# A change to a kernel

A Trainium2 kernel in raw Bass. Each change is traced through the code before it is run; then its result is given, and at the end why.

## The inputs

From the reference program:

~~~python
kernel_name = 'mk_seq_preln_d1_jaxref_r4_4eb185'
~~~

The reference program's inputs, by name, type and shape:

~~~text
L0_attn_x: float32 [32, 512, 256]
L0_attn_ln_g: float32 [256]
L0_attn_ln_b: float32 [256]
L0_attn_in_proj_w: float32 [1024, 256]
L0_attn_conv_w: float32 [512, 1, 4]
L0_attn_conv_b: float32 [512]
L0_attn_x_proj_w: float32 [48, 512]
L0_attn_dt_proj_w: float32 [512, 16]
L0_attn_dt_proj_b: float32 [512]
L0_attn_A_log: float32 [512, 16]
L0_attn_D: float32 [512]
L0_attn_out_proj_w: float32 [256, 512]
L0_attn_glu_w: float32 [512, 256]
L0_attn_glu_b: float32 [512]
L0_ffn_gate_w: float32 [256, 64]
L0_ffn_shared_gate_w: float32 [256, 1]
L0_ffn_shared_gate_up_w: float32 [256, 1024]
L0_ffn_shared_down_w: float32 [512, 256]
L0_ffn_expert_gate_up_w: float32 [64, 256, 256]
L0_ffn_expert_down_w: float32 [64, 128, 256]
~~~

## The kernel

This version passes the check below. Parts that the changes do not touch are left out, as marked.

~~~python
from contextlib import ExitStack
import concourse.bass as bass
from concourse import mybir
F32 = mybir.dt.float32
BF16 = mybir.dt.bfloat16
I32 = mybir.dt.int32
ACT = mybir.ActivationFunctionType
ALU = mybir.AluOpType
AX = mybir.AxisListType
P = 128
B, L, DM = 32, 512, 256
T = B * L
NT = L // P
FM = DM // P
DI = 2 * DM
J = DI // P
N = 16
# ... lines 18 to 21 left out
IS = 512
KS = IS // P
IE = 128
ROW = DM + E
TILES = T // P
# ... lines 27 to 34 stand in the diff
        def sb(name, shape, dt=F32):
            return ctx.enter_context(nc.sbuf_tensor(name, shape, dt))
        def sem(name):
            return ctx.enter_context(nc.semaphore(name))
        ident = sb("ident", [P, P])
        onehot = sb("onehot", [P, 2 * N], BF16)
# ... lines 41 to 47 left out
        g_sb, b_sb = vecs[:, 0:2], vecs[:, 2:4]
# ... lines 49 to 54 left out
        w_out = sb("w_out", [P, J, DM])
        w_glu = sb("w_glu", [P, FM, 2 * DM])
        w_r = sb("w_r", [P, FM, E + 1])
        w_sgu = sb("w_sgu", [P, FM, 2 * IS])
        w_sd = sb("w_sd", [P, KS, DM])
        decay = sb("decay", [P, 2, J, L])
        hs = sb("hs", [P, HR, J, L])
        b_all = sb("b_all", [P, 2, L])
        c_all = sb("c_all", [P, 2, L])
        xin = sb("xin", [P, NT, DM])
        xn = sb("xn", [P, NT, DM])
        xnT = sb("xnT", [P, FM, L])
# ... lines 67 to 69 left out
        parts = [sb(f"parts{h}", [P, L], BF16) for h in range(2)]
        sz = [sb(f"sz{h}", [P, J, L]) for h in range(2)]
        dt = [sb(f"dt{h}", [P, J, L]) for h in range(2)]
        dtu = [sb(f"dtu{h}", [P, J, L]) for h in range(2)]
        stats = sb("stats", [P, 3, NT, 6])
        mv = sb("mv", [P, 3, NT, 2])
# ... lines 76 to 82 stand in the diff
        pr = sb("pr", [P, NT, E])
        rep = sb("rep", [P, NT, E])
        top = sb("top", [P, NT, TOPK])
        maskb = sb("maskb", [P, NT, E], BF16)
        small = sb("small", [P, 6, NT])
        cnt = [sb(f"cnt{h}", [E, L]) for h in range(2)]
# ... lines 89 to 95 stand in the diff
        ER = 4
        ring_in = [sb(f"ring_in{i}", [P, 1], I32) for i in range(ER)]
# ... lines 98 to 112 left out
        ps = ctx.enter_context(nc.psum_tensor("ps", [P, 8, L], F32))
        ybank = ps[:, 0:4, :]
        bcbank = ps[:, 4, :]
        prbank = ps[:, 5, :]
        pobank = ps[:, 6:8, :]
        po_tok = pobank.rearrange("p a b -> p (a b)").rearrange("p (i d) -> p i d", i=NT)
# ... lines 119 to 126 left out
        prep_full, prep_read = sem("prep_full"), sem("prep_read")
        post_full, post_read = sem("post_full"), sem("post_read")
        conv_step = sem("conv_step")
        xc_ready = sem("xc_ready")
        z_ready = sem("z_ready")
        split = sem("split")
# ... lines 133 to 139 stand in the diff
        readout_ready = sem("readout_ready")
        summed = sem("summed")
        y_read = sem("y_read")
        route = sem("route")
        exp_ready = sem("exp_ready")
        hid_ready = sem("hid_ready")
        counts_ready = sem("counts_ready")
        rows_stored, out_stored, counts_stored = sem("rows_stored"), sem("out_stored"), sem("counts_stored")
# ... lines 148 to 153 left out
        e_weights = [sem(f"e_weights{i}") for i in range(ER)]
        e_t, e_tc, e_gu, e_act, e_hid, e_o, e_res = (
            sem(n) for n in ("e_t", "e_tc", "e_gu", "e_act", "e_hid", "e_o", "e_res"))
        x_v = x.rearrange("b (i p) d -> b p i d", p=P)
        out_v = out[0:T, :].rearrange("(b i p) d -> b p i d", p=P, i=NT)
        table_v = table.rearrange("(b i p) d -> b p i d", p=P, i=NT)
# ... lines 160 to 172 stand in the diff
        def wait_apart(eng, s, value):
            eng.wait_ge(s, value)
            if not isinstance(value, int):
                eng.sem_inc(passed, 1)
        @block.sync
        def _(sp):
# ... lines 179 to 183 left out
            for dst, src in (
# ... lines 185 to 196 left out
                (w_sgu[:, :, :], sgu_w.rearrange("(f p) n -> p f n", p=P)),
                (w_sd[:, :, :], sdown_w.rearrange("(k p) n -> p k n", p=P)),
            ):
# ... lines 200 to 206 stand in the diff
                    store(b - 1, 1 - h)
            def store(q, h):
                sp.wait_ge(post_read, q * POST_USES + POST_C + 1)
# ... lines 210 to 220 stand in the diff
            sp.dma_start(ends.rearrange("(e t) -> e t", t=TILES), tile_ends[:, :]).then_inc(ends_stored, 16)
            sp.wait_ge(ends_stored, 16)
            sp.wait_ge(summed, B * N)
            sp.dma_start(big, ends.rearrange("(a n) -> a n", a=1).broadcast_to([P, E * TILES]))\
                .then_inc(ends_back, 16)
            sp.wait_ge(state_ready, B * N)
# ... lines 227 to 243 left out
        def _(pool):
# ... lines 245 to 265 left out
                      allow_small_or_imprecise_dtypes=True).then_inc(consts, 1)
            def scan_input(b, h, n):
# ... lines 268 to 274 stand in the diff
                    .then_inc(input_ready, 1)
            def scales(s, which, k):
# ... lines 277 to 287 left out
            def split_bc(p, h):
# ... lines 289 to 295 left out
                pool.tensor_tensor(parts[h][96:128, :], xd[96:128, :], parts[h][96:128, :], ALU.subtract)\
                    .then_inc(split, 1)
                pool.wait_ge(split, 4 * p + 4)
            def step_sizes(p, h):
                pool.wait_ge(soft, 2 * p + 2)
# ... lines 301 to 307 stand in the diff
                    if prep and n == 2:
# ... lines 309 to 318 stand in the diff
                        split_bc(b + 1, 1 - h)
                    if prep and n == STEP_SLOT:
                        step_sizes(b + 1, 1 - h)
            scales(ln0, 0, 0)
            scales(ln1, 1, 0)
            keep_x(0, 0)
# ... lines 325 to 330 stand in the diff
            pool.wait_ge(prep_full, B * PREP_USES)
            pool.memset(xd[:, 0:DM], 0.0).then_inc(consts, 1)
            pool.wait_ge(slot_step, 4)
            pool.wait_ge(counts_stored, 16 * B)
# ... lines 335 to 370 left out
        @block.scalar
        def _(act):
# ... lines 373 to 405 stand in the diff
                act.wait_ge(conv_step, (p + 1) * J * TAPS)
                act.activation(xc[:, :, :], xc[:, :, :], ACT.Silu).then_inc(xc_ready, 1)
                act.activation(sz[h][:, :, :], sz[h][:, :, :], ACT.Silu).then_inc(z_ready, 1)
            def read_xd(p):
                act.wait_ge(prep_full, p * PREP_USES + PREP_S + 1)
                wait(act, split, 4 * p)
                act.copy(xd[:, :], prbank).then_inc(prep_read, 1)
            def read_dt(p, h, j):
                act.wait_ge(prep_full, p * PREP_USES + PREP_D + j + 1)
                wait(act, state_ready, (p - 1) * N)
                act.activation(ab[:, j, :], prbank, ACT.Abs, bias=db_sb[:, j:j + 1])
                act.activation(dt[h][:, j, :], prbank, ACT.Relu, bias=db_sb[:, j:j + 1]).then_inc(prep_read, 1)
            def softplus(p):
                act.wait_ge(prep_read, p * PREP_USES + PREP_USES)
                act.activation(ab, ab, ACT.Exp, scale=-1.0).then_inc(soft, 1)
                act.wait_ge(soft, 2 * p + 1)
# ... lines 422 to 430 stand in the diff
                i.then_inc(post_read, 1)
            def read_x2T(q):
                act.wait_ge(post_full, q * POST_USES + POST_XT + 1)
                act.copy(x2T[:, :, :], pobank).then_inc(post_read, 1)
            def router_exp(q):
                act.wait_ge(route, q * ROUTES + 2)
                for i in range(NT):
                    act.activation(pr[:, i, :], lg[:, i, 0:E], ACT.Exp, bias=negmax[:, i:i + 1],
                                   accum_out=esum[:, i:i + 1])
                act.activation(eg.unsqueeze(2), lg[:, :, E:E + 1], ACT.Exp, scale=-1.0).then_inc(exp_ready, 1)
            def read_counts(q, h):
                act.wait_ge(post_full, q * POST_USES + POST_C + 1)
                wait(act, counts_stored, 16 * q)
                act.wait_ge(made, MADE)
                act.activation(cnt[h][:, :], pobank[0:E, 0, :], ACT.Identity, bias=cnt[1 - h][:, L - 1:L])\
                    .then_inc(post_read, 1)
# ... lines 447 to 526 stand in the diff
                    act.wait_ge(e_gu, e - 1)
                act.copy(geT[r % 2], ps[:, r % 2, 0:DM].rearrange("p (f n) -> p f n", f=FM)).then_inc(e_tc, 1)
# ... lines 529 to 536 left out
            with act.Fori(1, E // ER) as it:
                for r in range(ER):
# ... lines 539 to 558 stand in the diff
                pe.wait_ge(ln1, 3 * p + 3)
                use_prep(p, PREP_T + f)
                for i in range(NT):
                    m = pe.transpose(prbank[:, i * P:(i + 1) * P], xn[:, i, f * P:(f + 1) * P], ident[:, :])
                m.then_inc(prep_full, 1)
            def project_in(p, u, col):
                pe.wait_ge(prep_read, p * PREP_USES + PREP_T + FM)
                use_prep(p, u)
                for f in range(FM):
# ... lines 568 to 601 stand in the diff
                    for f in range(FM):
                        m = pe.transpose(po_tok[:, i, f * P:(f + 1) * P], sg[:, f, i * P:(i + 1) * P], ident[:, :])
                m.then_inc(post_full, 1)
# ... lines 605 to 618 left out
            def count(q):
                pe.wait_ge(route, q * ROUTES + MASK_STEP)
                use_post(q, POST_C)
                for i in range(NT):
                    at = (NT - 1 - i) * P
# ... lines 624 to 720 stand in the diff
                    pe.wait_ge(e_tc, e - 1)
                for f in range(FM):
                    m = pe.transpose(ps[:, r % 2, f * P:(f + 1) * P], got[r][:, f * P:(f + 1) * P], ident[:, :])
                m.then_inc(e_t, 1)
                pe.wait_ge(e_weights[r], (e // ER + 1) * 32 if isinstance(e, int) else e_turn(e, r) * 2)
# ... lines 726 to 746 left out
        def _(dve):
# ... lines 748 to 769 left out
            def moments_x(p):
                dve.wait_ge(x_loaded, 16 * p + 16)
# ... lines 772 to 778 stand in the diff
                moments(ln1, 1, p, xn)
# ... lines 780 to 782 left out
            def conv(p, j):
                dve.wait_ge(prep_read, p * PREP_USES + PREP_X + j + 1)
                if j == 0:
                    wait(dve, summed, (p - 1) * N + 1)
                dve.tensor_scalar(xc[:, j, :], xpad[:, j, 0:L], cw_sb[:, j, 0:1], cb_sb[:, j:j + 1],
                                  ALU.mult, ALU.add).then_inc(conv_step, 1)
                for k in range(1, TAPS):
                    dve.wait_ge(conv_step, (p * J + j) * TAPS + k)
                    dve.scalar_tensor_tensor(xc[:, j, :], xpad[:, j, k:k + L], cw_sb[:, j, k:k + 1], xc[:, j, :],
                                             ALU.mult, ALU.add).then_inc(conv_step, 1)
# ... lines 793 to 800 stand in the diff
                for f in range(FM):
                    i = dve.scalar_tensor_tensor(sg[:, f, :], pobank[:, f, :], gb_sb[:, f:f + 1], sg[:, f, :],
                                                 ALU.add, ALU.mult)
                i.then_inc(post_read, 1)
# ... lines 805 to 808 left out
            def moments_x1(q):
                dve.wait_ge(post_read, q * POST_USES + POST_MT + 1)
                moments(ln2, 2, q, x1)
# ... lines 812 to 820 left out
            def choose(q):
                at = [q * ROUTES + 2]
# ... lines 823 to 843 left out
                dve.tensor_tensor(rows[:, :, DM:ROW], pr[:, :, :], wide(s8, E), ALU.mult).then_inc(route, 1)
            def mul_up(q, k):
                dve.wait_ge(post_full, q * POST_USES + POST_SU + k + 1)
                if k == 0:
# ... lines 848 to 878 stand in the diff
                    dve.wait_ge(decay_ready, g + 1)
                    dve.wait_ge(input_ready, g + 1)
                    dve.tensor_tensor_scan(hs[:, n % HR].rearrange("p j l -> p (j l)"),
# ... lines 882 to 894 stand in the diff
                        if n == 1:
# ... lines 896 to 914 stand in the diff
            dve.wait_ge(slot_step, 1)
# ... lines 916 to 957 left out
                expert(e, e % ER, False)
# ... lines 959 to 977 stand in the diff
    from concourse.bass_utils import run_bass_kernel_spmd as run
# ... lines 979 to 1004 left out
~~~

## The check

Each version is built for the chip and then run in the instruction-level simulator with its race detector on. The run must end, and the outputs must be finite and agree with the reference within bounds. A version can fail by a data race, a semaphore race, a deadlock, NaN or inf, wrong values, a read of memory that it has not written, or a refusal by the build. The simulator fills memory that was never written with NaN and refuses most reads of bytes that still belong to an earlier tile. The race detector takes semaphore waits and drains, with what follows from them, as order. Queue order serves between TensorE's matmuls and transposes, except in the row-tile case below; on another engine it does not order a compute instruction's write after an earlier compute instruction's read, whatever the distance. It also counts as data races, when nothing orders them, two engines on one PSUM bank and 32-partition quadrant, reads included; two matmuls from different row tiles of one tiling mode into one bank and quadrant; and two Pool instructions in which different Q7 cores both read or both write the same 16 partitions, the cores being counted from each operand's start partition. A wait on an engine's compute instruction covers its earlier compute instructions. Most reads of SBUF or PSUM bytes last written under another tensor's name are refused, padding included.

## Change 1, to the kernel above

~~~diff
--- before.py
+++ after.py
@@ -27,8 +27,8 @@
 EPS = 1e-5
 HR = 4
 PREP_T, PREP_X, PREP_Z, PREP_S, PREP_D, PREP_USES = 0, 2, 6, 10, 11, 15
-(POST_M, POST_G, POST_V, POST_MT, POST_XT, POST_R, POST_C,
- POST_SG, POST_SU, POST_DN, POST_USES) = (0, 1, 2, 3, 4, 5, 6, 7, 9, 11, 12)
+(POST_M, POST_G, POST_V, POST_MT, POST_XT, POST_R, POST_SG, POST_C,
+ POST_SG2, POST_SU, POST_SU2, POST_DN, POST_USES) = range(13)
 def mamba_moe(nc, x, vectors, in_wT, conv_w, x_wT, dt_wT, a_log, out_wT, glu_wT, router_w, sgu_w, sdown_w, egu_w, edown_w, out, counts, table, ends):
     ctx = ExitStack()
     with ctx:
@@ -76,7 +76,7 @@
         rstd = sb("rstd", [P, 3, NT])
         minus_half = sb("minus_half", [P, NT])
         xs = [sb(f"xs{h}", [P, NT, DM]) for h in range(2)]
-        yz = sb("yz", [P, J, L])
+        hid = sb("hid", [P, J, L])
         mT = sb("mT", [P, FM, L])
         rows = sb("rows", [P, NT, ROW])
         lg = sb("lg", [P, NT, E + 1])
@@ -89,7 +89,8 @@
         tile_ends = sb("tile_ends", [E, TILES])
         ab = xpad[:, :, PAD:PAD + L]
         sg = xn[:, :, :].rearrange("p a b -> p (a b)").rearrange("p (f l) -> p f l", f=FM)
-        hid, x2T, x1 = yz, mT, xn
+        x2T, x1 = mT, xn
+        outb = mT[:, :, :].rearrange("p f l -> p (f l)")
         negmax, esum, rsum, s8, eg, gate_s = (small[:, i, :] for i in range(6))
         tau, loc = dt[0][:, 0, 0:E], dt[0][:, 0, E:2 * E]
         idx1, idx_in, idx_out = (dt[0][:, 1, i * E:(i + 1) * E].bitcast(I32) for i in range(3))
@@ -133,7 +134,8 @@
         soft = sem("soft")
         dt_ready = sem("dt_ready")
         x_summed, xs_ready = sem("x_summed"), sem("xs_ready")
-        bc_full, bc_copied = sem("bc_full"), sem("bc_copied")
+        b_full, b_copied = sem("b_full"), sem("b_copied")
+        c_full, c_copied = sem("c_full"), sem("c_copied")
         decay_ready = sem("decay_ready")
         input_ready = sem("input_ready")
         state_ready = sem("state_ready")
@@ -160,13 +162,13 @@
         counts_v = counts.rearrange("e (b l) -> b e l", l=L)
         block = ctx.enter_context(nc.Block())
         def turns(eng, turn):
-            turn(0, 0, True, False)
-            turn(1, 1, True, True)
+            turn(0, 0, True, False, False)
+            turn(1, 1, True, True, False)
             with eng.Fori(1, B // 2 - 1) as it:
-                turn(it * 2, 0, True, True)
-                turn(it * 2 + 1, 1, True, True)
-            turn(B - 2, 0, True, True)
-            turn(B - 1, 1, False, True)
+                turn(it * 2, 0, True, True, True)
+                turn(it * 2 + 1, 1, True, True, True)
+            turn(B - 2, 0, True, True, True)
+            turn(B - 1, 1, False, True, True)
         def wait(eng, s, value):
             if not (isinstance(value, int) and value <= 0):
                 eng.wait_ge(s, value)
@@ -200,7 +202,9 @@
                 sp.dma_start(dst, src).then_inc(loaded, 16)
             def at(v, q):
                 return v[q] if isinstance(q, int) else v[bass.ds(q, 1)].squeeze(0)
-            def turn(b, h, prep, post):
+            def turn(b, h, prep, post, finish):
+                if finish:
+                    store_out(b - 2)
                 if not isinstance(b, int) or b + 2 < B:
                     load_x(b + 2)
                 if post:
@@ -210,11 +214,14 @@
                 sp.dma_start(at(counts_v, q), cnt[h][:, :]).then_inc(counts_stored, 16)
                 sp.wait_ge(route, ROUTES * q + ROUTES)
                 sp.dma_start(at(table_v, q), rows[:, :, :]).then_inc(rows_stored, 16)
+            def store_out(q):
                 sp.wait_ge(post_read, q * POST_USES + POST_USES)
-                sp.dma_start(at(out_v, q), x1[:, :, :]).then_inc(out_stored, 16)
+                sp.dma_start(at(out_v, q), outb.rearrange("p (i d) -> p i d", i=NT)).then_inc(out_stored, 16)
             load_x(1)
             turns(sp, turn)
+            store_out(B - 2)
             store(B - 1, 1)
+            store_out(B - 1)
             sp.wait_ge(consts, CONSTS)
             sp.dma_start(out[T:T + CAP, :], xd[:, 0:DM]).then_inc(pad_stored, 16)
             sp.wait_ge(counts_ready, B)
@@ -268,7 +275,7 @@
                 g = b * N + n
                 if n == 0:
                     pool.wait_ge(dt_ready, 2 * b + 2)
-                pool.wait_ge(bc_copied, g * 2 + 1)
+                pool.wait_ge(b_copied, g + 1)
                 wait(pool, summed, g - HR + 1)
                 pool.tensor_tensor(hs[:, n % HR], dtu[h][:, :, :],
                                    b_all[:, n % 2, :].unsqueeze(1).broadcast_to([P, J, L]), ALU.mult)\
@@ -301,7 +308,7 @@
                 pool.tensor_tensor(dt[h][:, :, :], dt[h][:, :, :], ab, ALU.add).then_inc(dt_ready, 1)
                 pool.wait_ge(dt_ready, 2 * p + 1)
                 pool.tensor_tensor(dtu[h][:, :, :], dt[h][:, :, :], xc[:, :, :], ALU.mult).then_inc(dt_ready, 1)
-            def turn(b, h, prep, post):
+            def turn(b, h, prep, post, finish):
                 for n in range(N):
                     if prep and n == 1:
                         scales(ln0, 0, b + 1)
@@ -309,10 +316,10 @@
                         scales(ln1, 1, b + 1)
                     if post and n == LN2_SLOT:
                         scales(ln2, 2, b - 1)
-                    if n < N - 1:
-                        scan_input(b, h, n + 1)
+                    if n < N - 2:
+                        scan_input(b, h, n + 2)
                     elif prep:
-                        scan_input(b + 1, 1 - h, 0)
+                        scan_input(b + 1, 1 - h, n + 2 - N)
                     if prep and n == XS_SLOT:
                         keep_x(b + 1, 1 - h)
                     if prep and n == SPLIT_SLOT:
@@ -325,6 +332,7 @@
             split_bc(0, 0)
             step_sizes(0, 0)
             scan_input(0, 0, 0)
+            scan_input(0, 0, 1)
             turns(pool, turn)
             scales(ln2, 2, B - 1)
             pool.wait_ge(split, 4 * B)
@@ -373,33 +381,34 @@
             act.wait_ge(loaded, 16 * LOADS)
             act.activation(neg_a[:, :, :], neg_a[:, :, :], ACT.Exp).then_inc(made, 1)
             def copy_b(g, n):
-                act.wait_ge(bc_full, g * 2 + 1)
+                act.wait_ge(b_full, g + 1)
                 wait(act, input_ready, g - 1)
-                act.copy(b_all[:, n % 2, :], bcbank).then_inc(bc_copied, 1)
+                act.copy(b_all[:, n % 2, :], bcbank).then_inc(b_copied, 1)
             def copy_c(g, n):
-                act.wait_ge(bc_full, g * 2 + 2)
+                act.wait_ge(c_full, g + 1)
                 wait(act, readout_ready, g - 1)
-                act.copy(c_all[:, n % 2, :], bcbank).then_inc(bc_copied, 1)
-            def decays(b, h, n):
+                act.copy(c_all[:, n % 2, :], bcbank).then_inc(c_copied, 1)
+            def decays(b, h, n, blocks):
                 g = b * N + n
-                if n == 0:
-                    act.wait_ge(dt_ready, 2 * b + 1)
-                wait(act, state_ready, g - 1)
-                for j in range(J):
+                if 0 in blocks:
+                    if n == 0:
+                        act.wait_ge(dt_ready, 2 * b + 1)
+                    wait(act, state_ready, g - 1)
+                for j in blocks:
                     i = act.activation(decay[:, n % 2, j, 1:L], dt[h][:, j, 1:L], ACT.Exp, scale=neg_a[:, j, n:n + 1])
-                i.then_inc(decay_ready, 1)
-            def read_xnT(p):
-                for f in range(FM):
-                    act.wait_ge(prep_full, p * PREP_USES + PREP_T + f + 1)
-                    act.activation(xnT[:, f, :], prbank, ACT.Identity, bias=b_sb[:, f:f + 1],
-                                   scale=g_sb[:, f:f + 1]).then_inc(prep_read, 1)
+                if J - 1 in blocks:
+                    i.then_inc(decay_ready, 1)
+            def read_xnT(p, f):
+                act.wait_ge(prep_full, p * PREP_USES + PREP_T + f + 1)
+                act.activation(xnT[:, f, :], prbank, ACT.Identity, bias=b_sb[:, f:f + 1],
+                               scale=g_sb[:, f:f + 1]).then_inc(prep_read, 1)
             def read_xp(p, j):
                 act.wait_ge(prep_full, p * PREP_USES + PREP_X + j + 1)
                 wait(act, dt_ready, 2 * p)
                 act.copy(xpad[:, j, PAD:PAD + L], prbank).then_inc(prep_read, 1)
             def read_z(p, h, j):
                 act.wait_ge(prep_full, p * PREP_USES + PREP_Z + j + 1)
-                wait(act, y_read, p - 1)
+                wait(act, post_full, (p - 2) * POST_USES + POST_M + 1)
                 act.copy(sz[h][:, j, :], prbank).then_inc(prep_read, 1)
             def silus(p, h):
                 act.wait_ge(prep_read, p * PREP_USES + PREP_Z + J)
@@ -422,9 +431,10 @@
                 act.activation(ab, ab, ACT.Ln, bias=1.0).then_inc(soft, 1)
             def gelu(q):
                 act.wait_ge(post_full, q * POST_USES + POST_M + 1)
+                wait(act, out_stored, 16 * q)
                 act.activation(mT[:, :, :], pobank, ACT.Gelu).then_inc(post_read, 1)
             def glu_gate(q):
-                wait(act, out_stored, 16 * q)
+                wait(act, post_read, q * POST_USES)
                 act.wait_ge(post_full, q * POST_USES + POST_G + 1)
                 for f in range(FM):
                     i = act.activation(sg[:, f, :], pobank[:, f, :], ACT.Sigmoid, bias=gb_sb[:, FM + f:FM + f + 1])
@@ -447,80 +457,80 @@
                 act.wait_ge(post_read, q * POST_USES + POST_C + 1)
                 act.copy(tile_ends[:, bass.ds(q * NT, NT)], cnt[h][:, P - 1:L:P]).then_inc(counts_ready, 1)
             def read_gates(q, k):
-                act.wait_ge(post_full, q * POST_USES + POST_SG + k + 1)
+                act.wait_ge(post_full, q * POST_USES + (POST_SG, POST_SG2)[k] + 1)
                 act.copy(hid[:, 2 * k:2 * k + 2, :], pobank).then_inc(post_read, 1)
             def hid_silu(q):
-                act.wait_ge(post_read, q * POST_USES + POST_SG + 2)
+                act.wait_ge(post_read, q * POST_USES + POST_SG2 + 1)
                 act.activation(hid[:, :, :], hid[:, :, :], ACT.Silu).then_inc(hid_ready, 1)
-            def turn(b, h, prep, post):
+            def prep_at(p, h, at):
+                for f in range(FM):
+                    if at == T_AT[f]:
+                        read_xnT(p, f)
+                for j in range(J):
+                    if at == X_AT[j]:
+                        read_xp(p, j)
+                    if at == Z_AT[j]:
+                        read_z(p, h, j)
+                    if at == D_AT[j]:
+                        read_dt(p, h, j)
+                if at == SILU_AT:
+                    silus(p, h)
+                if at == PX_AT[1]:
+                    read_xd(p)
+                if at == SOFT_AT:
+                    softplus(p)
+            def post_at(q, h, at):
+                if at == M_AT[3]:
+                    gelu(q)
+                if at == G_AT[1]:
+                    glu_gate(q)
+                if at == XT_AT:
+                    read_x2T(q)
+                if at == EXP_AT:
+                    router_exp(q)
+                if at == SG_AT[1]:
+                    read_gates(q, 0)
+                if at == C_AT:
+                    read_counts(q, h)
+                if at == SG_AT[3]:
+                    read_gates(q, 1)
+                if at == HID_AT:
+                    hid_silu(q)
+            def turn(b, h, prep, post, finish):
                 p, q = b + 1, b - 1
+                def others(at):
+                    if prep:
+                        prep_at(p, 1 - h, at)
+                    if post:
+                        post_at(q, 1 - h, at)
                 for n in range(N):
                     g = b * N + n
-                    if n < N - 2:
-                        copy_b(g + 2, n)
-                    elif prep:
-                        copy_b(g + 2, n)
-                    if n < N - 1:
-                        decays(b, h, n + 1)
-                    elif prep:
-                        decays(b + 1, 1 - h, 0)
-                    if prep:
-                        if n == T_SLOT:
-                            read_xnT(p)
-                        for j in X_SLOTS.get(n, ()):
-                            read_xp(p, j)
-                        for j in Z_SLOTS.get(n, ()):
-                            read_z(p, 1 - h, j)
-                    if n < N - 2 or prep:
+                    ahead = (b, h, n + 2) if n < N - 2 else (p, 1 - h, n + 2 - N)
+                    more = n < N - 2 or prep
+                    if more:
+                        decays(*ahead, (0, 1))
+                    others((n, 1))
+                    if n < N - 3 or prep:
+                        copy_b(g + 3, n + 1)
+                    if more:
+                        decays(*ahead, (2,))
+                    others((n, 2))
+                    if more:
                         copy_c(g + 2, n)
-                    if prep:
-                        if n == SILU_SLOT:
-                            silus(p, 1 - h)
-                        if n == XD_SLOT:
-                            read_xd(p)
-                        if n in D_SLOTS:
-                            for j in D_SLOTS[n]:
-                                read_dt(p, 1 - h, j)
-                        if n == SOFT_SLOT:
-                            softplus(p)
-                    if post:
-                        post_act(q, 1 - h, n)
-            def post_act(q, h, n):
-                if n == M_SLOT:
-                    gelu(q)
-                if n == G_SLOT:
-                    glu_gate(q)
-                if n == XT_SLOT:
-                    read_x2T(q)
-                if n == RE_SLOT:
-                    router_exp(q)
-                if n == C_SLOT:
-                    read_counts(q, h)
-                if n == SG_SLOT:
-                    read_gates(q, 0)
-                if n == SG_SLOT + 1:
-                    read_gates(q, 1)
-                if n == HID_SLOT:
-                    hid_silu(q)
+                        decays(*ahead, (3,))
+                    others((n, 3))
             act.wait_ge(made, MADE)
-            read_xnT(0)
-            for j in range(J):
-                read_xp(0, j)
-            for j in range(J):
-                read_z(0, 0, j)
-            silus(0, 0)
-            read_xd(0)
-            for j in range(J):
-                read_dt(0, 0, j)
-            softplus(0)
-            copy_b(0, 0)
-            copy_c(0, 0)
-            decays(0, 0, 0)
-            copy_b(1, 1)
-            copy_c(1, 1)
+            places = [(n, k) for n in range(N) for k in (1, 2, 3)]
+            for at in places:
+                prep_at(0, 0, at)
+            for n in range(2):
+                copy_b(n, n)
+                copy_c(n, n)
+                decays(0, 0, n, range(J))
+            copy_b(2, 2)
             turns(act, turn)
-            for n in range(N):
-                post_act(B - 1, (B - 1) % 2, n)
+            for at in places:
+                post_at(B - 1, 1, at)
             def expert(e, r, first):
                 act.wait_ge(e_t, e + 1)
                 if not first:
@@ -539,20 +549,31 @@
                     expert(it * ER + r, r, False)
         @block.tensor
         def _(pe):
-            def broadcast(g, h, n, c):
-                wait(pe, bc_copied, g * 2 + c)
-                pe.matmul(bcbank, onehot[:, c * N + n:c * N + n + 1].broadcast_to([P, P]), parts[h][:, :],
-                          start=True, stop=True).then_inc(bc_full, 1)
+            def one_row(h, row):
+                return pe.matmul(bcbank, onehot[:, row:row + 1].broadcast_to([P, P]), parts[h][:, :],
+                                 start=True, stop=True)
+            def broadcast_b(g, h, n):
+                wait(pe, c_copied, g - 1 if not isinstance(g, int) or g > 2 else g)
+                if isinstance(g, int) and g == 3:
+                    pe.wait_ge(b_copied, 3)
+                one_row(h, n).then_inc(b_full, 1)
+            def broadcast_c(g, h, n):
+                last = isinstance(g, int) and g == B * N - 1
+                pe.wait_ge(b_copied, g + 1 if last else g + 2)
+                if last:
+                    pe.wait_ge(c_copied, g)
+                one_row(h, N + n).then_inc(c_full, 1)
             def start_y(b):
                 pe.wait_ge(xc_ready, b + 1)
                 wait(pe, y_read, b)
                 for j in range(J):
                     pe.matmul(ybank[:, j, :], d_diag[:, j, :], xc[:, j, :], start=True, stop=False)
-            def sum_states(g, n):
-                pe.wait_ge(readout_ready, g + 1)
-                for j in range(J):
-                    i = pe.matmul(ybank[:, j, :], ident[:, :], hs[:, n % HR, j, :], start=False, stop=(n == N - 1))
-                i.then_inc(summed, 1)
+            def sum_states(g, n, j):
+                if j == 0:
+                    pe.wait_ge(readout_ready, g + 1)
+                i = pe.matmul(ybank[:, j, :], ident[:, :], hs[:, n % HR, j, :], start=False, stop=(n == N - 1))
+                if j == J - 1:
+                    i.then_inc(summed, 1)
             def use_prep(p, u):
                 wait(pe, prep_read, p * PREP_USES + u)
             def turn_xn(p, f):
@@ -568,34 +589,41 @@
                     m = pe.matmul(prbank, w_in[:, f, col * P:(col + 1) * P], xnT[:, f, :],
                                   start=(f == 0), stop=(f == FM - 1))
                 m.then_inc(prep_full, 1)
-            def project_x(p):
-                pe.wait_ge(xc_ready, p + 1)
-                use_prep(p, PREP_S)
-                for j in range(J):
+            def project_x(p, half):
+                if half == 0:
+                    pe.wait_ge(xc_ready, p + 1)
+                    use_prep(p, PREP_S)
+                for j in (2 * half, 2 * half + 1):
                     m = pe.matmul(prbank, w_x[:, j, :], xc[:, j, :], start=(j == 0), stop=(j == J - 1))
-                m.then_inc(prep_full, 1)
+                if half == 1:
+                    m.then_inc(prep_full, 1)
             def project_dt(p, j):
+                if j == 0:
+                    pe.wait_ge(prep_read, p * PREP_USES + PREP_S + 1)
                 use_prep(p, PREP_D + j)
                 pe.matmul(prbank, w_dt[:, j * P:(j + 1) * P], xd[0:2 * R, :], start=True, stop=True)\
                     .then_inc(prep_full, 1)
             def use_post(q, u):
                 wait(pe, post_read, q * POST_USES + u)
-            def project_out(q):
-                pe.wait_ge(y_read, q + 1)
-                use_post(q, POST_M)
-                for f in range(FM):
-                    for j in range(J):
-                        m = pe.matmul(pobank[:, f, :], w_out[:, j, f * P:(f + 1) * P], yz[:, j, :],
-                                      start=(j == 0), stop=(j == J - 1))
-                m.then_inc(post_full, 1)
-            def project_glu(q, u, half):
-                use_post(q, u)
-                for f in range(FM):
-                    for k in range(FM):
-                        col = (half * FM + f) * P
-                        m = pe.matmul(pobank[:, f, :], w_glu[:, k, col:col + P], mT[:, k, :],
-                                      start=(k == 0), stop=(k == FM - 1))
-                m.then_inc(post_full, 1)
+            def project_out(q, h, c):
+                f, half = c // 2, c % 2
+                if c == 0:
+                    pe.wait_ge(y_read, q + 1)
+                    use_post(q, POST_M)
+                for j in (2 * half, 2 * half + 1):
+                    m = pe.matmul(pobank[:, f, :], w_out[:, j, f * P:(f + 1) * P], sz[h][:, j, :],
+                                  start=(j == 0), stop=(j == J - 1))
+                if c == 3:
+                    m.then_inc(post_full, 1)
+            def project_glu(q, u, half, f):
+                if f == 0:
+                    use_post(q, u)
+                for k in range(FM):
+                    col = (half * FM + f) * P
+                    m = pe.matmul(pobank[:, f, :], w_glu[:, k, col:col + P], mT[:, k, :],
+                                  start=(k == 0), stop=(k == FM - 1))
+                if f == FM - 1:
+                    m.then_inc(post_full, 1)
             def turn_m(q):
                 use_post(q, POST_MT)
                 for i in range(NT):
@@ -624,97 +652,113 @@
                     m = pe.matmul(pobank[0:E, 0, :], maskb[:, i, :], steps_tri[:, at:at + L],
                                   start=(i == 0), stop=(i == NT - 1))
                 m.then_inc(post_full, 1)
-            def shared_up(q, u, first):
-                use_post(q, u)
-                for k in range(2):
-                    for f in range(FM):
-                        col = (first + k) * P
-                        m = pe.matmul(pobank[:, k, :], w_sgu[:, f, col:col + P], x2T[:, f, :],
-                                      start=(f == 0), stop=(f == FM - 1))
-                m.then_inc(post_full, 1)
-            def shared_down(q):
-                use_post(q, POST_DN)
-                for i in range(NT):
-                    for k in range(KS):
-                        m = pe.matmul(po_tok[:, i, :], hid[:, k, i * P:(i + 1) * P], w_sd[:, k, :],
-                                      start=(k == 0), stop=(k == KS - 1))
-                m.then_inc(post_full, 1)
-            def post_pe(q, n):
-                if n == M_SLOT:
-                    project_out(q)
-                if n == G_SLOT:
-                    project_glu(q, POST_G, 1)
-                if n == V_SLOT:
-                    project_glu(q, POST_V, 0)
-                if n == MT_SLOT:
+            def shared_up(q, u, block, k):
+                if k == 0:
+                    use_post(q, u)
+                for f in range(FM):
+                    m = pe.matmul(pobank[:, k, :], w_sgu[:, f, block * P:(block + 1) * P], x2T[:, f, :],
+                                  start=(f == 0), stop=(f == FM - 1))
+                if k == 1:
+                    m.then_inc(post_full, 1)
+            def shared_down(q, i):
+                if i == 0:
+                    use_post(q, POST_DN)
+                for k in range(KS):
+                    m = pe.matmul(po_tok[:, i, :], hid[:, k, i * P:(i + 1) * P], w_sd[:, k, :],
+                                  start=(k == 0), stop=(k == KS - 1))
+                if i == NT - 1:
+                    m.then_inc(post_full, 1)
+            def prep_at(p, at):
+                for f in range(FM):
+                    if at == T_AT[f]:
+                        turn_xn(p, f)
+                for j in range(J):
+                    if at == X_AT[j]:
+                        project_in(p, PREP_X + j, j)
+                    if at == Z_AT[j]:
+                        project_in(p, PREP_Z + j, J + j)
+                    if at == D_AT[j]:
+                        project_dt(p, j)
+                for half in range(2):
+                    if at == PX_AT[half]:
+                        project_x(p, half)
+            def post_at(q, h, at):
+                for c in range(4):
+                    if at == M_AT[c]:
+                        project_out(q, h, c)
+                for f in range(FM):
+                    if at == G_AT[f]:
+                        project_glu(q, POST_G, 1, f)
+                    if at == V_AT[f]:
+                        project_glu(q, POST_V, 0, f)
+                if at == MT_AT:
                     turn_m(q)
-                if n == XT_SLOT:
+                if at == XT_AT:
                     turn_x2(q)
-                if n == R_SLOT:
+                if at == R_AT:
                     logits(q)
-                if n == C_SLOT:
+                if at == C_AT:
                     count(q)
-                if n == SG_SLOT:
-                    shared_up(q, POST_SG, 0)
-                if n == SG_SLOT + 1:
-                    shared_up(q, POST_SG + 1, 2)
-                if n == SU_SLOT:
-                    shared_up(q, POST_SU, KS)
-                if n == SU_SLOT + 1:
-                    shared_up(q, POST_SU + 1, KS + 2)
-                if n == DN_SLOT:
-                    shared_down(q)
-            def turn(b, h, prep, post):
+                for k in range(KS):
+                    if at == SG_AT[k]:
+                        shared_up(q, (POST_SG, POST_SG2)[k // 2], k, k % 2)
+                    if at == SU_AT[k]:
+                        shared_up(q, (POST_SU, POST_SU2)[k // 2], KS + k, k % 2)
+                if at == DN_AT[0]:
+                    shared_down(q, 0)
+            def finish_at(q, at):
+                for i in range(1, NT):
+                    if at == DN_AT[i]:
+                        shared_down(q, i)
+            def turn(b, h, prep, post, finish):
                 p, q = b + 1, b - 1
+                def others(at):
+                    if finish:
+                        finish_at(q - 1, at)
+                    if prep:
+                        prep_at(p, at)
+                    if post:
+                        post_at(q, 1 - h, at)
                 for n in range(N):
                     g = b * N + n
-                    inside = n < N - 2
-                    hn, nn = (h, n + 2) if inside else (1 - h, n + 2 - N)
-                    if inside or prep:
-                        broadcast(g + 2, hn, nn, 0)
-                    if prep:
-                        if n == T_SLOT:
-                            turn_xn(p, 0)
-                            turn_xn(p, 1)
-                        for j in X_SLOTS.get(n, ()):
-                            project_in(p, PREP_X + j, j)
-                        for j in Z_SLOTS.get(n, ()):
-                            project_in(p, PREP_Z + j, J + j)
-                    if inside or prep:
-                        broadcast(g + 2, hn, nn, 1)
-                    if prep:
-                        if n == XD_SLOT:
-                            project_x(p)
-                        if n in D_SLOTS:
-                            if n == min(D_SLOTS):
-                                pe.wait_ge(prep_read, p * PREP_USES + PREP_S + 1)
-                            for j in D_SLOTS[n]:
-                                project_dt(p, j)
-                    if post:
-                        post_pe(q, n)
+                    others((n, 1))
                     if n == 0:
                         start_y(b)
-                    sum_states(g, n)
+                    sum_states(g, n, 0)
+                    if n < N - 3:
+                        broadcast_b(g + 3, h, n + 3)
+                    elif prep:
+                        if n == N - 3:
+                            pe.wait_ge(split, 4 * p + 4)
+                        broadcast_b(g + 3, 1 - h, n + 3 - N)
+                    sum_states(g, n, 1)
+                    others((n, 2))
+                    sum_states(g, n, 2)
+                    if n < N - 2:
+                        broadcast_c(g + 2, h, n + 2)
+                    elif prep:
+                        broadcast_c(g + 2, 1 - h, n + 2 - N)
+                    sum_states(g, n, 3)
+                    others((n, 3))
             pe.wait_ge(loaded, 16 * LOADS)
             pe.wait_ge(consts, 8)
             pe.wait_ge(made, MADE)
-            turn_xn(0, 0)
-            turn_xn(0, 1)
-            for j in range(J):
-                project_in(0, PREP_X + j, j)
-            for j in range(J):
-                project_in(0, PREP_Z + j, J + j)
-            project_x(0)
-            for j in range(J):
-                project_dt(0, j)
+            places = [(n, k) for n in range(N) for k in (1, 2, 3)]
+            for at in places:
+                prep_at(0, at)
             pe.wait_ge(split, 4)
             for n in range(2):
-                for c in range(2):
-                    broadcast(n, 0, n, c)
-            turns_pe = turn
-            turns(pe, turns_pe)
-            for n in range(N):
-                post_pe(B - 1, n)
+                broadcast_b(n, 0, n)
+                pe.wait_ge(b_copied, n + 1)
+                one_row(0, N + n).then_inc(c_full, 1)
+            pe.wait_ge(c_copied, 2)
+            broadcast_b(2, 0, 2)
+            turns(pe, turn)
+            for at in places:
+                finish_at(B - 2, at)
+                post_at(B - 1, 1, at)
+            for at in places:
+                finish_at(B - 1, at)
             def expert(e, r, first):
                 pe.wait_ge(e_gathered[r], (e // ER + 1) * 16 if isinstance(e, int) else e_turn(e, r))
                 if not first:
@@ -772,7 +816,7 @@
                 moments(ln0, 0, p, xin)
             def norm_x(p):
                 wait(dve, prep_full, (p - 1) * PREP_USES + PREP_T + FM)
-                wait(dve, out_stored, 16 * (p - 2))
+                wait(dve, post_read, (p - 2) * POST_USES)
                 normalise(ln0, 0, p, xin, xn)
                 dve.wait_ge(ln0, 3 * p + 3)
                 dve.tensor_tensor(xin[:, :, :], xin[:, :, :], xn[:, :, :], ALU.add).then_inc(x_summed, 1)
@@ -793,8 +837,7 @@
             def gate_y(q, h):
                 dve.wait_ge(summed, (q + 1) * N)
                 dve.wait_ge(z_ready, q + 1)
-                wait(dve, post_full, q * POST_USES)
-                dve.tensor_tensor(yz[:, :, :], ybank, sz[h][:, :, :], ALU.mult).then_inc(y_read, 1)
+                dve.tensor_tensor(sz[h][:, :, :], ybank, sz[h][:, :, :], ALU.mult).then_inc(y_read, 1)
             def glu(q):
                 dve.wait_ge(post_full, q * POST_USES + POST_V + 1)
                 dve.wait_ge(post_read, q * POST_USES + POST_G + 1)
@@ -848,31 +891,32 @@
                     dve.wait_ge(hid_ready, q + 1)
                 dve.tensor_tensor(hid[:, 2 * k:2 * k + 2, :], pobank, hid[:, 2 * k:2 * k + 2, :], ALU.mult)\
                     .then_inc(post_read, 1)
-            def add_shared(q, h):
+            def add_shared(q):
                 dve.wait_ge(post_full, q * POST_USES + POST_DN + 1)
                 for i in range(NT):
-                    k = dve.scalar_tensor_tensor(x1[:, i, :], po_tok[:, i, :], gate_s[:, i:i + 1], x1[:, i, :],
+                    k = dve.scalar_tensor_tensor(outb[:, i * DM:(i + 1) * DM], po_tok[:, i, :], gate_s[:, i:i + 1],
+                                                 x1[:, i, :],
                                                  ALU.mult, ALU.add)
                 k.then_inc(post_read, 1)
-            def post_dve(q, h, n):
-                if n == V_SLOT:
-                    glu(q)
-                if n == MT_SLOT:
+            def in_step(q, h, n):
+                if n == ADD_SLOT:
                     add_m(q, h)
-                    moments_x1(q)
                 if n == LN2_SLOT:
                     norm_x1(q)
-                if n == R_SLOT:
+                if n == UP_SLOTS[0]:
+                    mul_up(q, 0)
+                if n == UP_SLOTS[1]:
+                    mul_up(q, 1)
+            def after_step(q, h, n):
+                if n == GLU_SLOT:
+                    glu(q)
+                if n == ADD_SLOT:
+                    moments_x1(q)
+                if n == LOGIT_SLOT:
                     read_logits(q)
-                if n == CH_SLOT:
+                if n == CHOOSE_SLOT:
                     choose(q)
-                if n == SU_SLOT:
-                    mul_up(q, 0)
-                if n == SU_SLOT + 1:
-                    mul_up(q, 1)
-                if n == DN_SLOT:
-                    add_shared(q, h)
-            def turn(b, h, prep, post):
+            def turn(b, h, prep, post, finish):
                 p, q = b + 1, b - 1
                 for n in range(N):
                     g = b * N + n
@@ -882,13 +926,17 @@
                                            decay[:, n % 2].rearrange("p j l -> p (j l)"),
                                            hs[:, n % HR].rearrange("p j l -> p (j l)"), 0.0, ALU.mult, ALU.add)\
                         .then_inc(state_ready, 1)
-                    if n == 0 and post:
-                        gate_y(q, 1 - h)
+                    if post:
+                        if n == 0:
+                            gate_y(q, 1 - h)
+                        in_step(q, 1 - h, n)
                     dve.wait_ge(state_ready, g + 1)
-                    dve.wait_ge(bc_copied, g * 2 + 2)
+                    dve.wait_ge(c_copied, g + 1)
                     dve.tensor_tensor(hs[:, n % HR], hs[:, n % HR],
                                       c_all[:, n % 2, :].unsqueeze(1).broadcast_to([P, J, L]), ALU.mult)\
                         .then_inc(readout_ready, 1)
+                    if finish and n == END_SLOT:
+                        add_shared(q - 1)
                     if prep:
                         if n == 0:
                             moments_x(p)
@@ -896,19 +944,23 @@
                             norm_x(p)
                         if n == 2:
                             norm_again(p)
-                        for j in CONV_SLOTS.get(n, ()):
-                            conv(p, j)
+                        for j in range(J):
+                            if n == CONV_SLOTS[j]:
+                                conv(p, j)
                     if post:
-                        post_dve(q, 1 - h, n)
+                        after_step(q, 1 - h, n)
             moments_x(0)
             norm_x(0)
             norm_again(0)
             for j in range(J):
                 conv(0, j)
             turns(dve, turn)
-            gate_y(B - 1, (B - 1) % 2)
+            add_shared(B - 2)
+            gate_y(B - 1, 1)
             for n in range(N):
-                post_dve(B - 1, (B - 1) % 2, n)
+                in_step(B - 1, 1, n)
+                after_step(B - 1, 1, n)
+            add_shared(B - 1)
             dve.wait_ge(ends_back, 16)
             dve.wait_ge(consts, 8)
             dve.tensor_scalar(big, big, slot[:, 0:1], None, ALU.is_le).then_inc(slot_step, 1)
@@ -959,19 +1011,36 @@
 ROUTES, MASK_STEP = 10, 8
 CONSTS, MADE = 9, 9
 LOADS = 14
-T_SLOT = 3
-X_SLOTS = {4: (0, 1), 5: (2, 3)}
-CONV_SLOTS = {5: (0, 1), 6: (2, 3)}
-Z_SLOTS = {6: (0, 1), 7: (2, 3)}
-SILU_SLOT = 8
+T_AT = (3, 1), (3, 3)
+X_AT = (4, 1), (4, 3), (5, 2), (5, 3)
+CONV_SLOTS = 4, 5, 6, 7
+Z_AT = (6, 1), (6, 3), (7, 1), (8, 1)
+SILU_AT = (8, 3)
 XS_SLOT = 8
-XD_SLOT = 9
+PX_AT = (9, 2), (9, 3)
+D_AT = (10, 1), (11, 1), (11, 3), (12, 1)
 SPLIT_SLOT = 11
-D_SLOTS = {10: (0, 1), 11: (2, 3)}
-SOFT_SLOT = 12
+SOFT_AT = (12, 2)
 STEP_SLOT = 13
-M_SLOT, G_SLOT, V_SLOT, MT_SLOT, LN2_SLOT, XT_SLOT, R_SLOT, RE_SLOT, CH_SLOT, C_SLOT = 1, 3, 4, 5, 6, 7, 8, 9, 9, 10
-SG_SLOT, HID_SLOT, SU_SLOT, DN_SLOT = 10, 11, 12, 14
+M_AT = (1, 3), (2, 1), (2, 2), (2, 3)
+G_AT = (3, 2), (3, 3)
+V_AT = (4, 2), (5, 1)
+GLU_SLOT = 5
+MT_AT = (6, 2)
+ADD_SLOT = 7
+LN2_SLOT = 8
+XT_AT = (8, 2)
+R_AT = (9, 1)
+LOGIT_SLOT = 9
+EXP_AT = (10, 1)
+CHOOSE_SLOT = 10
+SG_AT = (10, 2), (10, 3), (12, 2), (12, 3)
+C_AT = (11, 2)
+HID_AT = (13, 1)
+SU_AT = (13, 1), (13, 2), (14, 2), (14, 3)
+UP_SLOTS = 14, 15
+DN_AT = (15, 3), (0, 1), (0, 3), (1, 1)
+END_SLOT = 1
 def kernel(**inputs):
     import concourse.bacc as bacc
     import numpy as np
~~~

### Trace

**1. Hunks in order.**
- POST indices: M0 G1 V2 MT3 XT4 R5 SG6 C7 SG2 8 SU9 SU2 10 DN11 USES12.
- `yz` [P,J,L] is replaced by `hid`, same size; `outb` is a view of `mT`.
- `bc_full/bc_copied` become `b_full/b_copied` and `c_full/c_copied` (bank 4).
- `turns` gains `finish`.
- SP: `store_out` is split from `store` and reads `outb`.
- Pool: scan inputs run two ahead (`hs`, `b_all`).
- ACT: decays two ahead, `copy_b` three ahead, work placed at (n,k); waits of `read_z`, `gelu`, `glu_gate` change.
- PE: `sum_states`, `project_out`, glu, `shared_up` and `shared_down` are cut into pieces; `shared_down` crosses into the next turn.
- DVE: `gate_y` works in place in `sz`; `add_shared` writes `outb` one turn later; slots move.

**2. Names and space.** `range(13)` yields 13 values for 13 names. `yz` took 4·512·4 = 8192 B per partition and `hid` takes the same, so growth is zero. Two semaphores are added, against the 256 on the core, of which some are reserved. `outb` has 2·512 = 1024 elements, equal to NT·DM = 4·256, so the DMA shapes agree.

**3. Bank 4.** The PE order is B0 C0 B1 C1 B2, then per step B(g+3), C(g+2): B3 C2 B4 C3.
- B1 waits c_copied 1. B2 waits 2. B3 follows B2 and waits `b_copied, 3`.
- B4 follows C2 and waits c_copied g-1 = 3. A symbolic g takes the same branch.
- C2 follows B3 and waits b_copied g+2 = 4.
- At the end B(511) is issued at n=12, C(510) waits 512, and C(511) follows C(510): it waits b_copied 512 and c_copied 511.

Each write follows the evacuation of the preceding use, so bank 4 has no conflict.

**4. Two-slot and four-slot rings.**
- `copy_b(g+3, n+1)` writes parity (g+1)%2 and waits input_ready g+2, which is scan_input(g+1) done.
- `copy_c(g+2)` waits readout_ready g+1, the readout of g.
- `decays` for g+2 wait state_ready g+1, the scan of g; blocks 2 and 3 come after that wait. The increment comes only with block 3.
- scan_input(g+2) writes hs slot (g-2)%4 and waits summed g-1, so g-2 has been summed. `summed` rises only at j=3.

Counts at the seam: n=14 gives scan_input(b+1, 0) with dt_ready 2p+2. Pool's `step_sizes` at slot 13 gives it after ACT's softplus at (12,2). The decay wait of 2p+1 is met there too.

**5. Does B(0) of the next sequence read `parts` too early?** It moves to n=13. `if n == N - 3: pe.wait_ge(split, 4 * p + 4)` precedes it, and Pool splits at slot 11 after `read_xd` at (9,3). The split's other operands belong to steps already run.

**6. In-place `sz`.** `gate_y(q, 1-h)` waits summed and z_ready, then writes sz[1-h]. `project_out` reads it after y_read q+1. In the same turn `read_z(p,1-h)` refills that buffer. Is that too early? It waits post_full (p-2)·12+1, the end of project_out(p-2), and p-2 = q. For p=0 and p=1 the value is negative and skipped, with no earlier reader. For b=2 (p=3) it is 13. The PE places M at (2,3) and Z at (6,1), so this wait makes no cycle.

**7. `xn`/`x1`/`sg`.** add_shared(b-2) reads x1 at n=1 of turn b. norm_x(b+1) then writes xn. Queue order would not suffice, but norm_x waits post_read (p-2)·12 = (b-1)·12, which includes add_shared(b-2). glu_gate(q) writes `sg` after post_full G. The PE at (3,3) issues turn_xn(p,1) before the glu piece, and matmuls complete in program order, so xn has been read. In the tail without norm_x, glu_gate's own `post_read, q*12` covers add_shared(q-1). choose(q), which rewrites gate_s, waits on exp_ready if its left-out lines do so. In turns with prep, norm_x's wait already orders it; in the last turn, read_logits follows post work that began after post_read q·12.

**8. `mT`/`outb`.** add_shared waits post_full DN+1, so every x2T read is over. store_out waits post_read (q+1)·12. gelu(q) waits out_stored 16·q, so the DMA of q-1 has landed. For turn 2, q=1: the SP begins with store_out(0), add_shared(0) runs at n=1, gelu at (2,3) waits 16. No cycle exists: store_out precedes the later SP waits of that turn.

**9. Post order.** PE: SG (10,2-3), C (11,2), SG2 (12,2-3), SU (13,1-2), SU2 (14,2-3), DN (15,3). use_post values are 6,7,8,9,10,11. ACT reads SG at (10,3), C at (11,2), SG2 at (12,3). hid_silu waits 9. mul_up uses POST_SU+k = 9, 10. The counts wait and the store use C+1 = 8, matching the new position.

**10. Does `in_step`, placed before the readout, block a cycle?**
- n=7: add_m needs MT from PE (6,2).
- n=8: norm_x1 needs Pool's ln2 scales at the start of Pool step 8. Pool's step 7 input needs summed through step 5 and B(9), copied at ACT step 6.
- n=14: mul_up(0) needs SU at (13,2) and hid_silu at (13,1).
- n=15: mul_up(1) needs SU2 at (14,3).

PE step n waits readout n, and each need lies at an earlier step. The others: V at (5,1) feeds glu at 5; XT (8,2) follows norm_x1; logits (9,1) feed slot 9; exp at (10,1); choose at 10; count at (11,2).

**11. Turn seam.** DN pieces at (0,1), (0,3), (1,1) precede M at (1,3). M waits post_read q·12, from add_shared after readout 1. start_y waits y_read b, given before readout 0. Accumulations cut in two keep their bank: project_out f=0 is c 0,1 and f=1 is c 2,3; project_x has nothing else in prbank between (9,2) and (9,3). In shared_down, a start in bank 6 for i=1 clears has_written bits only, and i=0 is complete by then; the Trainium skill says data stays.

**12. `xs` overwrite.** keep_x at Pool 8 follows `scales(ln2, 2, b-1)` in that step, which should wait on moments issued after add_m at 7. The bodies are left out, but the order of calls is preserved.

**13. Prep chain and tail.** conv slots 4,5,6,7 need X reads at (4,1), (4,3), (5,2), (5,3). silus (8,3) follows conv 7 and Z (8,1). project_x comes next. The tail finishes DN(B-2) before M(B-1), then `finish_at(B - 1, at)`. DVE and SP match it. The expert-phase aliases are left out; the SP reaches that phase only after store_out(B-1).

**14. Weighing.** No fault was found. The riskiest new access is add_shared's late write to `outb` and read of `x1`, closed by `wait(act, out_stored, 16 * q)` and `wait(dve, post_read, (p - 2) * POST_USES)`. The remaining risk is in left-out bodies. The version is expected to pass.

Verdict before the run: it passes the check (chance of passing: 88 in 100).

### Result

The version passed the check.

## Why change 1 passed

A near version failed with a data race:

~~~text
PsumBankConflict: PSUM bank conflict (core 0): PE WRITE(ps) and the earlier Activation READ(ps) both use PSUM bank 4, partitions 0-31, and nothing orders them: the earlier instruction is Activation instruction #37 and engine PE is only synchronized with Activation instructions through #32.
Prior Instruction I-1362 : ACT TensorCopy wait:S[input_ready]>=1 out=[dt.float32@b_all_set:[[1024, 128], [1, 512]]] in=[dt.float32@ps_set+2048:[[4096, 128], [1, 512]]]  update:S[b_copied]++1
[cut]
~~~

From that version to this one (the hunks that bear on the fault; 9 others are left out):

~~~diff
--- before.py
+++ after.py
@@ -555,4 +555,6 @@
             def broadcast_b(g, h, n):
                 wait(pe, c_copied, g - 1 if not isinstance(g, int) or g > 2 else g)
+                if isinstance(g, int) and g == 3:
+                    pe.wait_ge(b_copied, 3)
                 one_row(h, n).then_inc(b_full, 1)
             def broadcast_c(g, h, n):
~~~

Bank 4 could most easily have broken at the join between prologue and loop. In the loop, B(g+3) follows C(g+1), so `c_copied` at g+2 shows that the last use was evacuated. The prologue ends with `broadcast_b(2, 0, 2)`, so B(3) follows B(2) instead. Its `c_copied` wait is for 2, which the copy of C(1) already satisfies. The line that closes this is `if isinstance(g, int) and g == 3:` with `pe.wait_ge(b_copied, 3)`.

The near version lacks exactly that wait. Its message names an Activation read of PSUM bank 4 that waits `S[input_ready]>=1` and increments `b_copied`. That fits `copy_b(2, 2)`, whose wait is g - 1 = 1. The PE write is not identified by id; it is likely B(3).

The rule comes from the check and the message: PE and Activation may not both use a bank and quadrant with nothing ordering them. The Trainium skill's PSUM page states the same hazard for the chip: the hardware neither arbitrates nor stalls, and it raises `PSUM_COLLISION`. Whether the near version's timing would overlap on a chip is not run.

The end is closed separately: C(511) follows C(510) and also waits `c_copied` 511. The in-place `sz` is guarded by `read_z` waiting for the end of `project_out(p-2)`.

The trace in hindsight. The forecast was right. Step 3 decided it: it lists B0 C0 B1 C1 B2 B3 C2 B4 and gives B3 the wait `b_copied` 3, the very wait the near version lacks. Step 10 is false in "each need lies at an earlier step": `norm_x1` at n=8 needs `scales(ln2, 2, b - 1)`, which stands in Pool step 8. No cycle follows, because that call precedes step 8's `scan_input`, and Pool step 7's needs are summed 6 and `b_copied` 10, both met before. Steps 7 and 12 rested partly on left-out bodies (`choose`, `scales`, `keep_x`, `add_m`), and step 13 left the expert-phase aliases unseen; the pass settles these for the checker only.

To carry over. When a shared PSUM bank's uses are reordered and one is issued further ahead, list the bank's actual sequence across the prologue, the first loop step and the last, and check that each write waits for the copy of its immediate predecessor, since the steady-state wait may name a different semaphore.
